# A change to a kernel

A Trainium2 kernel in Tile for eight cores. Each change is traced through the code before it is run; then its result is given, and at the end why.

## The inputs

From the reference program:

~~~python
kernel_name = 'mk_cond_resid_d4_seqx_r2_4183fe'
~~~

The reference program's inputs, by name, type and shape, before any split over the cores:

~~~text
x: bfloat16 [128, 128, 2048]
cond_128: bfloat16 [128, 128]
fside_S_0: bfloat16 [128]
L0_cond_W0: bfloat16 [128, 128]
L0_cond_b0: bfloat16 [128]
L0_cond_W1: bfloat16 [128, 128]
L0_cond_b1: bfloat16 [128]
L0_cond_W2: bfloat16 [128, 8]
L0_cond_b2: bfloat16 [8]
L0_cond_weight: bfloat16 [8, 128, 128, 1]
L0_cond_bias_k: bfloat16 [8, 128]
L1_cond_weight: bfloat16 [128, 32, 9]
L1_cond_c_weight: bfloat16 [128, 128]
L2_cond_W0: bfloat16 [128, 128]
L2_cond_b0: bfloat16 [128]
L2_cond_W1: bfloat16 [128, 128]
L2_cond_b1: bfloat16 [128]
L2_cond_W2: bfloat16 [128, 8]
L2_cond_b2: bfloat16 [8]
L2_cond_weight: bfloat16 [8, 128, 128, 1]
L2_cond_bias_k: bfloat16 [8, 128]
L3_cond_weight: bfloat16 [128, 32, 9]
L3_cond_c_weight: bfloat16 [128, 128]
~~~

## The kernel

This version passes the check below.

~~~python
from contextlib import ExitStack
import numpy as np
import ml_dtypes
from concourse import bass, mybir
from concourse.replica_groups import logical_to_physical_core_id
from concourse.libnrt import PhysicalAddress, get_dma_mask_from_physical
BF = mybir.dt.bfloat16
F32 = mybir.dt.float32
ALU = mybir.AluOpType
ACT = mybir.ActivationFunctionType
AX = mybir.AxisListType
NARM = 256
T = 18
NX = 4
NR = 3
NPART = 2
BOUNDS = [0, 256, 512]
PIECES = {0: [(0, 4 * 254), (4 * 254, 2048)], 1: [(0, 4 * 254), (4 * 254, 2048)]}
EXTRA = {(0, 1): 0, (1, 1): 1}
NSEM = 7 * (NR + len(EXTRA)) + NR + 1
def input_shard_spec():
    return {}
def kernel(tc, ins, outs):
    nc = tc.nc
    out = outs[0]
    x = ins["x"]
    tab = np.zeros((128, 160), np.float32)
    tab[:, :128] = np.eye(128)
    tab[np.arange(128), 128 + np.arange(128) % 32] = 1.0
    table = nc.inline_tensor(tab.astype(ml_dtypes.bfloat16), name="seltable")
    def first_batch(eng):
        p = eng.partition_id()
        return p, eng.snap(nc.s_assert_within(18 * p + 128 * eng.snap(p == 0) - 18, 0, 110))
    with (
        tc.sbuf_pool(name="const", bufs=1) as cp,
        tc.sbuf_pool(name="outp", bufs=3) as op,
        tc.sbuf_pool(name="recv", bufs=1) as rp,
        tc.tile_pool(name="psum", bufs=8, space=bass.MemoryType.PSUM) as pp,
        ExitStack() as stack,
    ):
        def bank():
            return pp.tile([128, 512], F32, name="bank")
        ca = cp.tile([128, 128], BF, name="ca")
        nc.sync.dma_start(out=ca[:], in_=ins["cond_128"][:, :])
        sel = cp.tile([128, 160], BF, name="sel")
        nc.scalar.dma_start(out=sel[:], in_=table[:, :])
        ident = sel[:, 0:128]
        J = sel[:, 128:160]
        W = {0: {}, 1: {}, 2: {}, 3: {}}
        LONG = dict(bk="bias_k", W="weight", raw="weight", cw="c_weight")
        def load(q, L, nm):
            src = ins[f"L{L}_cond_{LONG.get(nm, nm)}"]
            shp, view = {
                "W0": ([128, 128], None), "W1": ([128, 128], None), "W2": ([128, 8], None), "cw": ([128, 128], None),
                "bk": ([8, 128], None), "raw": ([128, 32, 9], None),
                "b0": ([128, 1], "(p o) -> p o"), "b1": ([128, 1], "(p o) -> p o"), "b2": ([1, 8], "(o p) -> o p"),
                "W": ([128, 2, 4, 128], "w"),
            }[nm]
            if view == "w":
                src = src.rearrange("k o i u -> (k o) (i u)").rearrange("(h p c) i -> p h c i", h=2, p=128)
            elif view:
                src = src.rearrange(view, o=1)
            else:
                src = src[tuple(slice(None) for _ in shp)]
            t_ = cp.tile(shp, BF, name=f"{nm}_{L}")
            q.dma_start(out=t_[:], in_=src)
            W[L][nm] = t_
        xt = [cp.tile([128, 2048], BF, name=f"x{i}") for i in range(NX)]
        ones = cp.tile([1, T], BF, name="ones")
        nc.vector.memset(ones[:], 1.0)
        warm = cp.tile([1, T], F32, name="warm")
        nc.scalar.activation(warm[:], ones[:], ACT.Gelu)
        for L, nm in ((0, "W0"), (0, "b0"), (0, "W1"), (0, "b1"), (0, "W2"), (0, "b2"), (1, "raw"), (2, "W2"), (2, "b2"),
                      (2, "W"), (3, "raw")):
            load(nc.sync, L, nm)
        for L, nm in ((2, "W0"), (2, "b0"), (2, "W1"), (2, "b1"), (1, "cw"), (0, "bk"), (2, "bk")):
            load(nc.gpsimd, L, nm)
        fs = cp.tile([128, 1], BF, name="fs")
        nc.gpsimd.dma_start(out=fs[:], in_=ins["fside_S_0"].rearrange("(p o) -> p o", o=1))
        load(nc.gpsimd, 3, "cw")
        _, basea = first_batch(nc.scalar)
        load(nc.scalar, 0, "W")
        _, basev = first_batch(nc.vector)
        pid, base = first_batch(nc.sync)
        is0 = nc.sync.snap(pid == 0)
        not0 = nc.sync.snap(pid != 0)
        def load_x(t):
            kw = {} if t < NX else dict(cond=not0, cond_hint=True)
            nc.sync.dma_start(
                out=xt[t % NX][:], in_=x[bass.ds(base + (T - 1 - t), 1), :, :].rearrange("b c l -> (b c) l"), **kw
            )
        NB1 = 3
        X1 = [cp.tile([128, 4, 514], BF, name=f"X1_{i}") for i in range(NB1)]
        X2 = [cp.tile([128, 4, 512], BF, name=f"X2_{i}") for i in range(NB1)]
        X3 = [cp.tile([128, 4, 514], BF, name=f"X3_{i}") for i in range(NB1)]
        for L in (1, 3):
            W[L]["wp"] = cp.tile([128, 32, 15], BF, name=f"wp_{L}")
            nc.vector.memset(W[L]["wp"][:], 0.0)
        for t_ in X1 + X3:
            nc.vector.memset(t_[:, :, 0:1], 0.0)
            nc.vector.memset(t_[:, :, 513:514], 0.0)
        ps = bank()
        nc.tensor.matmul(ps[:, 0:128], ca[:, :], ident, start=True, stop=True)
        cT = cp.tile([128, T], BF, name="cT")
        nc.vector.tensor_copy(cT[:], ps[:, bass.ds(basev, T)])
        MIX = (0, 2)
        def dense(L, w, b, src, name):
            p_ = bank()
            nc.tensor.matmul(p_[:, 0:T], W[L][w][:], src[:], start=True, stop=True)
            h = cp.tile([128, T], BF, name=f"{name}_{L}")
            nc.scalar.activation(h[:], p_[:, 0:T], ACT.Gelu, bias=W[L][b][:, 0:1])
            return h
        h0 = [dense(L, "W0", "b0", cT, "h0") for L in MIX]
        nc.scalar.dma_start(out=xt[0][:], in_=x[bass.ds(basea + (T - 1), 1), :, :].rearrange("b c l -> (b c) l"))
        load_x(1)
        def attend(i):
            L = MIX[i]
            h1 = dense(L, "W1", "b1", h0[i], "h1")
            p2 = bank()
            z = p2[0:T, 0:8]
            nc.tensor.matmul(z, ones[:], W[L]["b2"][:], start=True, stop=False)
            nc.tensor.matmul(z, h1[:], W[L]["W2"][:], start=False, stop=True)
            nmx = cp.tile([T, 1], F32, name=f"nmx_{L}")
            nc.vector.reduce_max(nmx[:], z, axis=AX.X, negate=True)
            nc.vector.tensor_scalar_mul(nmx[:], nmx[:], 0.5)
            th = cp.tile([T, 8], F32, name=f"th_{L}")
            nc.scalar.activation(th[:], z, ACT.Tanh, bias=nmx[:, 0:1], scale=0.5)
            den = cp.tile([T, 8], F32, name=f"den_{L}")
            nc.vector.tensor_scalar(den[:], th[:], -1.0, 1.0, ALU.mult, ALU.add)
            nc.vector.reciprocal(den[:], den[:])
            e = cp.tile([T, 8], F32, name=f"e_{L}")
            nc.vector.scalar_tensor_tensor(e[:], th[:], 1.0, den[:], ALU.add, ALU.mult)
            sm = cp.tile([T, 1], F32, name=f"sm_{L}")
            nc.vector.reduce_sum(sm[:], e[:], axis=AX.X)
            nc.vector.reciprocal(sm[:], sm[:])
            attx = cp.tile([T, 8, 32], BF, name=f"attx_{L}")
            nc.vector.tensor_scalar(attx[:], e[:].unsqueeze(2).to_broadcast([T, 8, 32]), sm[:, 0:1], None, ALU.mult)
            pr = bank()
            for h in range(2):
                nc.tensor.matmul(pr[:, T * h:T * h + T], attx[:, 4 * h:4 * h + 4, :].rearrange("b k o -> b (k o)"),
                                 sel[0:T, 0:T], start=True, stop=True)
            rep = cp.tile([128, 2, T], F32, name=f"rep_{L}")
            S = cp.tile([128, 2, T, 32], BF, name=f"S_{L}")
            M = cp.tile([128, T, 128], BF, name=f"M_{L}")
            W[L]["rep"], W[L]["S"], W[L]["M"] = rep, S, M
            prv = pr[:, 0:2 * T].rearrange("p (h b) -> p h b", h=2)
            spread(nc.vector, L, prv, T - 2, T)
            nc.vector.tensor_copy(rep[:], prv)
            att = cp.tile([T, 8], BF, name=f"att_{L}")
            nc.vector.tensor_scalar(att[:], e[:], sm[:, 0:1], None, ALU.mult)
            W[L]["att"] = att
        def spread(eng, L, src, lo, hi):
            n = hi - lo
            eng.tensor_tensor(
                W[L]["S"][:, :, lo:hi, :],
                J.unsqueeze(1).unsqueeze(1).to_broadcast([128, 2, n, 32]),
                src[:, :, lo:hi].unsqueeze(3).to_broadcast([128, 2, n, 32]), ALU.mult)
        def biases(L):
            pa = bank()
            pb = bank()
            pbv = pb[:, 0:4 * T].rearrange("p (g b) -> p g b", g=4)
            attT = cp.tile([8, T], BF, name=f"attT_{L}")
            nc.tensor.matmul(pa[0:8, 0:T], W[L]["att"][:], sel[0:T, 0:T], start=True, stop=True)
            nc.vector.tensor_copy(attT[:], pa[0:8, 0:T])
            for g in range(4):
                for p in range(4):
                    nc.tensor.matmul(pbv[32 * p:32 * p + 32, g, :], W[L]["bk"][:, 32 * g:32 * g + 32], attT[:],
                                     start=True, stop=True, tile_position=(0, 32 * p))
            aP = cp.tile([128, 4, T], F32, name=f"aP_{L}")
            nc.vector.tensor_copy(aP[:], pbv)
            W[L]["aP"] = aP
        def mixed(L, lo, hi, on_act):
            w = W[L]
            S, M = w["S"], w["M"]
            n = hi - lo
            pm = bank()
            pv = pm[:, 0:4 * n * 32].rearrange("p (c b o) -> p c b o", c=4, b=n)
            idc = ident.rearrange("p (o c) -> p c o", c=4)
            for c in range(4):
                nc.tensor.matmul(pv[:, c], ident, idc[:, c].unsqueeze(1).to_broadcast([128, n, 32]),
                                 start=True, stop=False)
                for h in range(2):
                    nc.tensor.matmul(pv[:, c], w["W"][:, h, c, :], S[:, h, lo:hi, :], start=False, stop=(h == 1))
            dst = M[:, lo:hi, :].rearrange("p b (o c) -> p c b o", c=4)
            if on_act:
                nc.scalar.copy(dst, pv)
            else:
                nc.vector.tensor_copy(dst, pv)
        def toeplitz(L):
            w = W[L]
            wp = w["wp"]
            eng = nc.vector if L == 1 else nc.gpsimd
            eng.tensor_copy(wp[:, :, 3:12], w["raw"][:])
            eng.tensor_tensor(wp[:, :, 7], w["raw"][:, :, 4], J, ALU.add)
            E = cp.tile([128, 12, 4, 32], BF, name=f"E_{L}")
            for lo in range(0, 12, 4):
                src = bass.AP(wp[:].tensor, wp[:].offset + lo, [wp[:].ap[0], [1, 4], [1, 4], [15, 32]])
                if L == 3:
                    nc.gpsimd.tensor_copy(E[:, lo:lo + 4], src)
                else:
                    nc.scalar.copy(E[:, lo:lo + 4], src)
            Tt = cp.tile([128, 12, 128], BF, name=f"T_{L}")
            for q0 in (8, 4, 0):
                pt = bank()
                for q in range(q0, q0 + 4):
                    lhs = E[:, 11 - q].rearrange("c p i -> c (p i)")
                    nc.tensor.matmul(pt[:, 128 * (q - q0):128 * (q - q0) + 128], lhs, ident, start=True, stop=True)
                nc.scalar.copy(Tt[:, q0:q0 + 4, :], pt[:].rearrange("p (q o) -> p q o", q=4))
            w["T"] = Tt
        def context(L):
            w = W[L]
            pc = bank()
            nc.tensor.matmul(pc[:, 0:128], w["cw"][:], ident, start=True, stop=True)
            cwT = cp.tile([128, 128], BF, name=f"cwT_{L}")
            nc.vector.tensor_copy(cwT[:], pc[:, 0:128])
            pd = bank()
            nc.tensor.matmul(pd[:, 0:T], cwT[:], cT[:], start=True, stop=True)
            c1 = cp.tile([128, T], F32, name=f"c1_{L}")
            nc.scalar.activation(c1[:], pd[:, 0:T], ACT.Identity, bias=fs[:, 0:1])
            w["c1"] = c1
        def store(dst, src):
            nc.sync.dma_start(out=dst, in_=src, cond=is0, cond_hint=True)
        recvs = [rp.tile([128, 7, 2048], BF, name=f"recv{i}") for i in range(NR)]
        cc = stack.enter_context(tc.collective(
            replica_groups=[list(range(8))], shared_outs=[r_[:] for r_ in recvs], sems=NSEM))
        def exchange(t, O, i, order):
            slot = t % NR
            recv = recvs[slot]
            lo, hi = PIECES[t][i] if t in PIECES else (0, 2048)
            credit = cc.sems[NSEM - NR - 1 + slot]
            told = cc.sems[NSEM - 1]
            sem0 = 7 * (slot if i == 0 else NR + EXTRA[t, i])
            for arm in tc.SwitchCoreId([mybir.EngineType.Pool], n=NARM):
                me = arm.logical
                r = me % 8
                root = me - r
                phys0 = logical_to_physical_core_id(root, arm.node_id_4)
                if r == 0:
                    cc.wait_entry_barrier(synchronizes=[recv[:]])
                    for q in order:
                        if not q:
                            continue
                        physq = logical_to_physical_core_id(root + q, arm.node_id_4)
                        if t >= NR:
                            pa = PhysicalAddress.from_phys(physq, node_id=arm.node_id_4)
                            cc.remote_sem_update(credit, pid=pa.pnc, routing_id=pa.rid,
                                                 dma_engine_mask=get_dma_mask_from_physical(phys0, physq),
                                                 release=[recv[:, q - 1, :]], local_sem=told)
                        inc = bin(get_dma_mask_from_physical(physq, phys0)).count("1")
                        cc.wait_inc(cc.sems[sem0 + q - 1], inc, acquire=[recv[:, q - 1, lo:hi]])
                    if t == T - 1:
                        total = sum(
                            bin(get_dma_mask_from_physical(phys0, logical_to_physical_core_id(root + q, arm.node_id_4)))
                            .count("1") for q in range(1, 8))
                        cc.wait_inc(told, (T - NR) * total, block_collective=True)
                else:
                    pa = PhysicalAddress.from_phys(phys0, node_id=arm.node_id_4)
                    if t >= NR:
                        cc.wait_inc(credit, bin(get_dma_mask_from_physical(phys0, arm.pa.phys)).count("1"),
                                    block_collective=True)
                    cc.remote_dma(recv[:, r - 1, lo:hi], O[:, lo:hi], remote_sem=cc.sems[sem0 + r - 1],
                                  pid=pa.pnc, routing_id=pa.rid,
                                  dma_engine_mask=get_dma_mask_from_physical(arm.pa.phys, phys0))
            for q in order:
                if q == 0:
                    store(out[127 - t][:, lo:hi], O[:, lo:hi])
                else:
                    store(out[18 * (q - 1) + T - 1 - t][:, lo:hi], recv[:, q - 1, lo:hi])
        def mix_part(L, lb, src, dst, lo, hi):
            w = W[L]
            n = hi - lo
            per = 512 // n
            for g0 in range(0, 4, per):
                b = bank()
                k = min(per, 4 - g0)
                for g in range(g0, g0 + k):
                    o = b[:, (g - g0) * n:(g - g0 + 1) * n]
                    for p in range(4):
                        nc.tensor.matmul(o[32 * p:32 * p + 32, :], w["M"][:, lb, 32 * g:32 * g + 32], src(p)[:, lo:hi],
                                         start=True, stop=True, tile_position=(0, 32 * p))
                nc.vector.tensor_tensor(
                    dst[:, g0:g0 + k, 1 + lo:1 + hi], b[:, 0:k * n].rearrange("p (k n) -> p k n", k=k),
                    w["aP"][:, g0:g0 + k, lb:lb + 1].to_broadcast([128, k, n]), ALU.add)
        def conv_part(L, lb, src, dst, lo, hi):
            w = W[L]
            n = hi - lo
            per = 512 // n
            for p0 in range(0, 4, per):
                b = bank()
                k = min(per, 4 - p0)
                for p in range(p0, p0 + k):
                    o = b[:, (p - p0) * n:(p - p0 + 1) * n]
                    for s in (-1, 0, 1):
                        for g in range(4):
                            nc.tensor.matmul(o[32 * g:32 * g + 32, :], w["T"][:, 4 * (1 - s) + p, 32 * g:32 * g + 32],
                                             src[:, g, 1 + s + lo:1 + s + hi], start=(s == -1), stop=(s == 1),
                                             tile_position=(0, 32 * g))
                nc.scalar.activation(dst[:, p0:p0 + k, lo:hi], b[:, 0:k * n].rearrange("p (k n) -> p k n", k=k),
                                     ACT.Identity, bias=w["c1"][:, lb:lb + 1])
        def xv(t):
            return xt[t % NX][:].rearrange("c (j p) -> c p j", p=4)
        def ov(O):
            return O[:].rearrange("c (j p) -> c p j", p=4)
        def stage(s, t, O, part):
            lb = T - 1 - t
            i = t % NB1
            if s == 0:
                args = 0, lb, (lambda p: xv(t)[:, p, :]), X1[i]
            elif s == 1:
                args = 1, lb, X1[i], X2[i]
            elif s == 2:
                args = 2, lb, (lambda p: X2[i][:, p, :]), X3[i]
            else:
                args = 3, lb, X3[i], ov(O)
            off = (0, 1, 1, 2)[s]
            lo = BOUNDS[part] - (off if part else 0)
            hi = BOUNDS[part + 1] - (off if part < NPART - 1 else 0)
            (conv_part if s % 2 else mix_part)(*args, lo, hi)
        attend(0)
        mixed(0, T - 2, T, False)
        toeplitz(1)
        biases(0)
        context(1)
        Os = {}
        items = [(t, k) for t in range(T) for k in range(NPART)]
        def more(lo, hi):
            for L in MIX:
                spread(nc.gpsimd, L, W[L]["rep"], lo, hi)
                mixed(L, lo, hi, L == 0)
        def second():
            attend(1)
            mixed(2, T - 2, T, True)
            biases(2)
            load_x(2)
        def third():
            toeplitz(3)
            context(3)
            load_x(3)
        extra = {1: second, 2: third, 4: lambda: more(12, 16), 8: lambda: more(8, 12), 14: lambda: more(4, 8),
                 20: lambda: more(0, 4)}
        for wv in range(len(items) + 3):
            if wv in extra:
                extra[wv]()
            for s in (3, 2, 1, 0):
                if not 0 <= wv - s < len(items):
                    continue
                t, k = items[wv - s]
                if s == 3 and k == 0:
                    Os[t] = op.tile([128, 2048], BF, name="O")
                stage(s, t, Os.get(t), k)
                if s == 0 and k == NPART - 1 and t + NX < T:
                    load_x(t + NX)
                if s == 3:
                    j = BOUNDS[k + 1] - 2 if k < NPART - 1 else 512
                    for i, (lo, hi) in enumerate(PIECES.get(t, [(0, 2048)])):
                        if hi == 4 * j:
                            exchange(t, Os[t], i, (0, 1, 2, 3, 4, 5, 6, 7) if t < 2 else (1, 2, 4, 3, 5, 6, 7))
~~~

## The check

Each version is built for the chip and then run in the instruction-level simulator with its race detector on. The run must end, and the outputs must be finite and agree with the reference within bounds. A version can fail by a data race, a semaphore race, a deadlock, NaN or inf, wrong values, a read of memory that it has not written, or a refusal by the build. The simulator fills memory that was never written with NaN and refuses most reads of bytes that still belong to an earlier tile. Tile gives a tile its slot at its first write; tiles of one tag take their slots in the order in which the code first writes them, while other ready work may be reordered; a deadlock over slots is found when the kernel is built.

## Change 1, to the kernel above

~~~diff
--- before.py
+++ after.py
@@ -15,8 +15,8 @@
 NR = 3
 NPART = 2
 BOUNDS = [0, 256, 512]
-PIECES = {0: [(0, 4 * 254), (4 * 254, 2048)], 1: [(0, 4 * 254), (4 * 254, 2048)]}
-EXTRA = {(0, 1): 0, (1, 1): 1}
+PIECES = {t: [(0, 4 * 254), (4 * 254, 2048)] for t in range(4)}
+EXTRA = {(t, 1): t for t in PIECES}
 NSEM = 7 * (NR + len(EXTRA)) + NR + 1
 def input_shard_spec():
     return {}
@@ -79,7 +79,6 @@
         nc.gpsimd.dma_start(out=fs[:], in_=ins["fside_S_0"].rearrange("(p o) -> p o", o=1))
         load(nc.gpsimd, 3, "cw")
         _, basea = first_batch(nc.scalar)
-        load(nc.scalar, 0, "W")
         _, basev = first_batch(nc.vector)
         pid, base = first_batch(nc.sync)
         is0 = nc.sync.snap(pid == 0)
@@ -110,29 +109,36 @@
             h = cp.tile([128, T], BF, name=f"{name}_{L}")
             nc.scalar.activation(h[:], p_[:, 0:T], ACT.Gelu, bias=W[L][b][:, 0:1])
             return h
-        h0 = [dense(L, "W0", "b0", cT, "h0") for L in MIX]
-        nc.scalar.dma_start(out=xt[0][:], in_=x[bass.ds(basea + (T - 1), 1), :, :].rearrange("b c l -> (b c) l"))
-        load_x(1)
         def attend(i):
             L = MIX[i]
-            h1 = dense(L, "W1", "b1", h0[i], "h1")
+            h0 = dense(L, "W0", "b0", cT, "h0")
+            yield
+            h1 = dense(L, "W1", "b1", h0, "h1")
+            yield
             p2 = bank()
             z = p2[0:T, 0:8]
-            nc.tensor.matmul(z, ones[:], W[L]["b2"][:], start=True, stop=False)
-            nc.tensor.matmul(z, h1[:], W[L]["W2"][:], start=False, stop=True)
+            nc.tensor.matmul(z, h1[:], W[L]["W2"][:], start=True, stop=False)
+            nc.tensor.matmul(z, ones[:], W[L]["b2"][:], start=False, stop=True)
             nmx = cp.tile([T, 1], F32, name=f"nmx_{L}")
             nc.vector.reduce_max(nmx[:], z, axis=AX.X, negate=True)
+            yield
             nc.vector.tensor_scalar_mul(nmx[:], nmx[:], 0.5)
             th = cp.tile([T, 8], F32, name=f"th_{L}")
             nc.scalar.activation(th[:], z, ACT.Tanh, bias=nmx[:, 0:1], scale=0.5)
+            yield
             den = cp.tile([T, 8], F32, name=f"den_{L}")
             nc.vector.tensor_scalar(den[:], th[:], -1.0, 1.0, ALU.mult, ALU.add)
+            yield
             nc.vector.reciprocal(den[:], den[:])
+            yield
             e = cp.tile([T, 8], F32, name=f"e_{L}")
             nc.vector.scalar_tensor_tensor(e[:], th[:], 1.0, den[:], ALU.add, ALU.mult)
+            yield
             sm = cp.tile([T, 1], F32, name=f"sm_{L}")
             nc.vector.reduce_sum(sm[:], e[:], axis=AX.X)
+            yield
             nc.vector.reciprocal(sm[:], sm[:])
+            yield
             attx = cp.tile([T, 8, 32], BF, name=f"attx_{L}")
             nc.vector.tensor_scalar(attx[:], e[:].unsqueeze(2).to_broadcast([T, 8, 32]), sm[:, 0:1], None, ALU.mult)
             pr = bank()
@@ -145,10 +151,17 @@
             W[L]["rep"], W[L]["S"], W[L]["M"] = rep, S, M
             prv = pr[:, 0:2 * T].rearrange("p (h b) -> p h b", h=2)
             spread(nc.vector, L, prv, T - 2, T)
-            nc.vector.tensor_copy(rep[:], prv)
+            if i == 0:
+                mixed(L, T - 2, T, False)
             att = cp.tile([T, 8], BF, name=f"att_{L}")
             nc.vector.tensor_scalar(att[:], e[:], sm[:, 0:1], None, ALU.mult)
             W[L]["att"] = att
+            nc.vector.tensor_copy(rep[:], prv)
+            yield
+        def side_by_side(*chains):
+            chains = list(chains)
+            while chains:
+                chains = [c for c in chains if next(c, c) is not c]
         def spread(eng, L, src, lo, hi):
             n = hi - lo
             eng.tensor_tensor(
@@ -197,8 +210,11 @@
                 src = bass.AP(wp[:].tensor, wp[:].offset + lo, [wp[:].ap[0], [1, 4], [1, 4], [15, 32]])
                 if L == 3:
                     nc.gpsimd.tensor_copy(E[:, lo:lo + 4], src)
+                elif lo == 0:
+                    nc.vector.tensor_copy(E[:, lo:lo + 4], src)
                 else:
                     nc.scalar.copy(E[:, lo:lo + 4], src)
+                yield
             Tt = cp.tile([128, 12, 128], BF, name=f"T_{L}")
             for q0 in (8, 4, 0):
                 pt = bank()
@@ -206,6 +222,7 @@
                     lhs = E[:, 11 - q].rearrange("c p i -> c (p i)")
                     nc.tensor.matmul(pt[:, 128 * (q - q0):128 * (q - q0) + 128], lhs, ident, start=True, stop=True)
                 nc.scalar.copy(Tt[:, q0:q0 + 4, :], pt[:].rearrange("p (q o) -> p q o", q=4))
+                yield
             w["T"] = Tt
         def context(L):
             w = W[L]
@@ -278,9 +295,14 @@
                     for p in range(4):
                         nc.tensor.matmul(o[32 * p:32 * p + 32, :], w["M"][:, lb, 32 * g:32 * g + 32], src(p)[:, lo:hi],
                                          start=True, stop=True, tile_position=(0, 32 * p))
-                nc.vector.tensor_tensor(
-                    dst[:, g0:g0 + k, 1 + lo:1 + hi], b[:, 0:k * n].rearrange("p (k n) -> p k n", k=k),
-                    w["aP"][:, g0:g0 + k, lb:lb + 1].to_broadcast([128, k, n]), ALU.add)
+                if (g0 // per) % 2 == 0:
+                    nc.vector.tensor_tensor(
+                        dst[:, g0:g0 + k, 1 + lo:1 + hi], b[:, 0:k * n].rearrange("p (k n) -> p k n", k=k),
+                        w["aP"][:, g0:g0 + k, lb:lb + 1].to_broadcast([128, k, n]), ALU.add)
+                else:
+                    for g in range(g0, g0 + k):
+                        nc.scalar.activation(dst[:, g, 1 + lo:1 + hi], b[:, (g - g0) * n:(g - g0 + 1) * n], ACT.Identity,
+                                             bias=w["aP"][:, g, lb:lb + 1])
         def conv_part(L, lb, src, dst, lo, hi):
             w = W[L]
             n = hi - lo
@@ -295,8 +317,11 @@
                             nc.tensor.matmul(o[32 * g:32 * g + 32, :], w["T"][:, 4 * (1 - s) + p, 32 * g:32 * g + 32],
                                              src[:, g, 1 + s + lo:1 + s + hi], start=(s == -1), stop=(s == 1),
                                              tile_position=(0, 32 * g))
-                nc.scalar.activation(dst[:, p0:p0 + k, lo:hi], b[:, 0:k * n].rearrange("p (k n) -> p k n", k=k),
-                                     ACT.Identity, bias=w["c1"][:, lb:lb + 1])
+                o, d = b[:, 0:k * n].rearrange("p (k n) -> p k n", k=k), dst[:, p0:p0 + k, lo:hi]
+                if (p0 // per) % 2 == 0:
+                    nc.scalar.activation(d, o, ACT.Identity, bias=w["c1"][:, lb:lb + 1])
+                else:
+                    nc.vector.tensor_scalar_add(d, o, w["c1"][:, lb:lb + 1])
         def xv(t):
             return xt[t % NX][:].rearrange("c (j p) -> c p j", p=4)
         def ov(O):
@@ -316,11 +341,15 @@
             lo = BOUNDS[part] - (off if part else 0)
             hi = BOUNDS[part + 1] - (off if part < NPART - 1 else 0)
             (conv_part if s % 2 else mix_part)(*args, lo, hi)
-        attend(0)
-        mixed(0, T - 2, T, False)
-        toeplitz(1)
+        def loads_first():
+            yield
+            load(nc.scalar, 0, "W")
+            yield
+            nc.scalar.dma_start(out=xt[0][:], in_=x[bass.ds(basea + (T - 1), 1), :, :].rearrange("b c l -> (b c) l"))
+            load_x(1)
+            yield
+        side_by_side(attend(0), attend(1), loads_first(), toeplitz(1))
         biases(0)
-        context(1)
         Os = {}
         items = [(t, k) for t in range(T) for k in range(NPART)]
         def more(lo, hi):
@@ -328,12 +357,12 @@
                 spread(nc.gpsimd, L, W[L]["rep"], lo, hi)
                 mixed(L, lo, hi, L == 0)
         def second():
-            attend(1)
+            context(1)
             mixed(2, T - 2, T, True)
             biases(2)
             load_x(2)
         def third():
-            toeplitz(3)
+            side_by_side(toeplitz(3))
             context(3)
             load_x(3)
         extra = {1: second, 2: third, 4: lambda: more(12, 16), 8: lambda: more(8, 12), 14: lambda: more(4, 8),
~~~

### Trace

1. Hunks in order.
- `PIECES` and `EXTRA` now cover t = 0..3, so `NSEM` grows; this touches `cc.sems`, `recvs` and the loops in `exchange`.
- `load(nc.scalar, 0, "W")` leaves the start-up block and reappears in `loads_first`, with the x[0] and x[1] loads.
- `attend` becomes a generator with `h0` inside, the two z matmuls swapped, `mixed` inside for i == 0, and the `rep` copy last.
- `side_by_side` is new; `toeplitz` yields, and its lo == 0 copy for L = 1 goes to Vector.
- `mix_part` sends odd groups to Scalar; `conv_part` sends odd groups to Vector.
- `context(1)` moves into `second`, and `toeplitz(3)` is driven by `side_by_side`.

2. Semaphore indices. `len(EXTRA)` is 4, so `NSEM` = 7·7 + 3 + 1 = 53. First pieces use `7 * slot`, indices 0..20. Second pieces use `7 * (NR + EXTRA[t, i])`: t = 0 gives 21..27, t = 1 gives 28..34, t = 2 gives 35..41, t = 3 gives 42..48. Credits are `NSEM - NR - 1 + slot` = 49..51 and `told` is 52. No two roles share an index.

3. Piece bounds. Stage 3 has `off` 2, so k = 0 gives j = 254 and `4 * j` = 1016, the hi of piece 0; k = 1 gives 2048. Each t in 0..3 makes two `exchange` calls, and each t from 4 to 17 makes one. For t = 2 and 3 `order` lacks 0, so only received rows are stored. Output rows 127 and 126 come from t = 0 and 1 and rows 0..125 from the other cores, so coverage stands.

4. What does t = 3 do that t = 2 does not? `if t >= NR:` is true at t = 3 with NR = 3, and that line has no test on i. At i = 0 the root runs `cc.remote_sem_update(credit, ...)` for each q, with `release=[recv[:, q - 1, :]]` and `local_sem=told`, then waits for piece 0 on semaphores 0..6. At i = 1 it does the same again: a second credit per core and a second increment of `told`. In the passing code no t >= 3 had two pieces.

5. Do the senders match? Each sender runs `cc.wait_inc(credit, ...)` under the same `if t >= NR`, also in both calls. Two credits are sent and two are consumed on semaphore 49, so credits balance and no sender is left waiting. The second release names the whole row, including the piece 0 columns that the stores read, so it is declared behind those stores. Piece 1 then lands in columns 1016..2047 only, and piece 0 is already in place. No data is overwritten early.

6. Does `told` match its one wait? At t = T - 1 the root runs `cc.wait_inc(told, (T - NR) * total, block_collective=True)`, where `total` sums the DMA-engine counts over q = 1..7. The factor is 18 - 3 = 15. Updates by the code: t = 3 twice, t = 4..17 once each, which is 2 + 14 = 16 rounds. Each round adds `total`, since each update uses the mask from phys0 to physq that the sum uses. So 16·`total` increments aim at a wait for 15·`total`.

7. Is that surplus harmless? In the passing code the wait needed every increment, so meeting it proved that every update had left. Now any 15·`total` of the 16·`total` satisfy it. Updates to different cores run as DMA work, and the Trainium skill's DMA page says nothing orders DMAs across the 16 engines and that an intermediate count does not say which transfers have landed. The last round at t = 17 can therefore still be incrementing `told` when the wait is met by the rest. At least `total` increments have no wait that covers them. This is a wait that different increments can meet, and it is in the code on every schedule. How `wait_inc` treats the remainder is not printed, but no later line consumes it.

8. Could the remaining hunks fail earlier? Names first. In `side_by_side` round 1 builds both `h0` tiles and E[0:4]; round 2 both `h1` and the load of W[0]; round 3 both z and the load of x[0]; rounds 4 to 6 the three `pt` groups. `attend(0)` reaches `mixed` in round 10, when `W[0]["W"]` exists; `W[0]["S"]` and `W[0]["M"]` are set just above it. `toeplitz(1)` sets `w["T"]` in round 7. `next(c, c) is not c` keeps a chain that yields None and drops an exhausted one.

9. Bank slots. First writes run: ps, two h0, two h1, two p2, then pt (8 banks held at most), pt, pt, pr, pm, pr, pm-free tail, then pa and pb in `biases(0)`. Correction: only `attend(0)` runs `mixed`, so there is one pm there, between the two pr banks. Each earlier bank is freed by a read that waits on nothing later: h0 by its Gelu, p2 by `th`, pt by its copy. pr of `attend(0)` is held until the `rep` copy, after pm's copy on Vector, while pm takes a slot freed long before. No cycle forms.

10. Swapped z matmuls: `start=True` is now on the `h1` product and `stop=True` on the bias product, both over the same 18 × 8 output. The accumulating second matmul finds the bits set by the first, so the sum is unchanged.

11. Split evacuations. `mix_part` stage 0 has n = 256, per = 2: g0 = 0 goes to Vector, g0 = 2 to Scalar in two activations with bias `aP[:, g, lb:lb+1]`, an F32 [128, 1]. Stage 2 part 1 has n = 257, per = 1, so g = 1 and 3 go to Scalar. `conv_part` stage 3 part 1 has n = 258, per = 1; odd p use `tensor_scalar_add` with an F32 [128, 1] scalar and a PSUM input. Each `bank()` is read by one engine, and both engines may read PSUM. The widths cover all 512 columns as before.

12. `context(1)` is called at wv = 1 before the stages of that trip, and stage 1 first runs at wv = 1, so `w["c1"]` exists. `context(3)` and the drained `toeplitz(3)` come at wv = 2, ahead of stage 3 at wv = 3. The Vector copy of E reads `wp` after Vector wrote it, and Tile tracks that dependency.

13. Weighing. The compute rearrangement closes: names, banks, shapes and accumulations hold. The fault is the second credit round at t = 3, which gives `told` 16·`total` against a wait for 15·`total`. Credits balance, so a hang is unlikely, and the data come out right, so values should agree. The forecast is a semaphore race on `told`; a refusal over the leftover count is the lesser possibility.

Verdict before the run: it fails with a semaphore race (chance of passing: 7 in 100).

### Result

The version failed with a semaphore race.

~~~text
concourse.bass_interp.WorkerRaceCondition: Worker process crashed during simulation: 1 (exit code 1)
Worker 1 raised bass_rust.SemaphoreRace: Pool (I-72938) waits for semaphore $153 collective_52_88 >= 1200, which can be met by Pool (I-4661) (incremented it to 16), Pool (I-4663) (incremented it to 32), Pool (I-4665) (incremented it to 40), Pool (I-4667) (incremented it to 56), Pool (I-4669) (incremented it to 64), Pool (I-4671) (incremented it to 72), Pool (I-4673) (incremented it to 80), Pool (I-5751) (incremented it to 96), Pool (I-5753) (incremented it to 112), Pool (I-5755) (incremented it to 120), Pool (I-5757) (incremented it to 136), Pool (I-5759) (incremented it to 144), Pool (I-5761) [cut]
~~~

## Trying a fix

Steps 4, 6 and 7 found this fault. Semaphore $153 is `told`: the first seven increments reach 80, which is `total`, so 1200 is 15 rounds, while t = 3 signals twice and makes 16. One credit per t, at i = 0 on root and senders, restores 15.

~~~diff
--- before.py
+++ after.py
@@ -259,5 +259,5 @@
                             continue
                         physq = logical_to_physical_core_id(root + q, arm.node_id_4)
-                        if t >= NR:
+                        if t >= NR and i == 0:
                             pa = PhysicalAddress.from_phys(physq, node_id=arm.node_id_4)
                             cc.remote_sem_update(credit, pid=pa.pnc, routing_id=pa.rid,
@@ -273,5 +273,5 @@
                 else:
                     pa = PhysicalAddress.from_phys(phys0, node_id=arm.node_id_4)
-                    if t >= NR:
+                    if t >= NR and i == 0:
                         cc.wait_inc(credit, bin(get_dma_mask_from_physical(phys0, arm.pa.phys)).count("1"),
                                     block_collective=True)
~~~

Rounds t = 3..17 now give `told` exactly 15 times 80, the awaited 1200. The first credit releases the whole row, after both stores of t = 0, and its blocking wait also holds the sender's later piece 1, so that piece needs no second credit. Sends and waits stay paired. The remaining risk is a fault in the rearranged start-up or the split evacuations that the race hid; the trace found none. Chance of passing: 88 in 100.

The patched version passed the check.

The pass confirms that one credit per batch, at `i == 0`, closes the race; the two edited tests were run only together, and the patched version was not run on a chip. The patch cures the fault: 15 rounds meet a wait for 15. It drops only the redundant second credit, and both pieces at t = 3 stay. By the code, another place to mend is the factor, `(T - NR + 1) * total`, with both credits kept; that was not run.

## Why change 1 failed

A wait for at least a count of DMA increments is sound only if each increment that it leaves uncounted is ordered after the wait, or after the increments that it counted; this is settled from the tools' source. Nothing orders the extra round of `told` in either way. Before the change the same test `if t >= NR:` was protected because only t = 0 and 1 had pieces. By the printed code the outputs do not depend on the missed increments, since each core waits for its credits before it sends. But the wait no longer shows that every increment of `told` has landed, and the counts awaited at the end of the kernel are only those announced, here 1200 of 1280. What a late increment would do on a chip is not shown.

The trace in hindsight. Step 6 decided it, with steps 4 and 5 supplying the missing test on i and the balanced credits. The doubt left in step 7, how `wait_inc` treats the remainder, is settled by the result: the detector reports it as a semaphore race. Step 9's slot order rests on the rule that tiles of one tag are first written in code order, and its "pm-free tail" was put right within the step. The patched version passed with the start-up and the split evacuations unchanged, so no second fault was hidden behind the race.

To carry over. When a change splits a step into several pieces, recount every credit and local increment made per call against any final wait whose total is computed per step, such as `(T - NR) * total`.
